# A change to a kernel

A Trainium2 kernel in raw Bass. Each change is traced through the code before it is run; then its result is given, and at the end why.

## The inputs

From the reference program:

~~~python
kernel_name = 'mk_decoder_postln_d2_seqx_r8_69ca25'
~~~

The reference program's inputs, by name, type and shape:

~~~text
x: float32 [4, 256, 256]
ctx_512: float32 [4, 256, 64]
L0_attn_w_q: float32 [256, 2048]
L0_attn_b_q: float32 [2048]
L0_attn_w_k: float32 [256, 2048]
L0_attn_b_k: float32 [2048]
L0_attn_w_v: float32 [256, 2048]
L0_attn_b_v: float32 [2048]
L0_attn_w_o: float32 [2048, 256]
L0_attn_b_o: float32 [256]
L0_xattn_Wq: float32 [64, 64]
L0_xattn_Wk: float32 [64, 64]
L0_xattn_gamma_raw: float32 []
L0_ffn_weight: float32 [256, 256]
L0_ffn_scale: float32 [256]
L0_ffn_expert_masks: float32 [32, 256, 256]
L0_ffn_router_w: float32 [32, 256]
L1_attn_Wq: float32 [256, 2048]
L1_attn_Wk: float32 [256, 512]
L1_attn_Wv: float32 [256, 512]
L1_attn_Wo: float32 [2048, 256]
L1_attn_head_scale: float32 [1, 16, 1, 1]
L1_xattn_W_k: float32 [64, 64]
L1_xattn_b_k: float32 [64]
L1_xattn_ln_gamma: float32 [256]
L1_xattn_ln_beta: float32 [256]
L1_ffn_w_router: float32 [256, 16]
L1_ffn_we1: float32 [16, 256, 128]
L1_ffn_we3: float32 [16, 256, 128]
L1_ffn_we2: float32 [16, 128, 256]
L1_ffn_ws1: float32 [256, 512]
L1_ffn_ws3: float32 [256, 512]
L1_ffn_ws2: float32 [512, 256]
~~~

## The kernel

This version passes the check below. Parts that the changes do not touch are left out, as marked.

~~~python
import concourse.bass as bass
from concourse import mybir
from contextlib import ExitStack
F32 = mybir.dt.float32
F32R = mybir.dt.float32r
BF16 = mybir.dt.bfloat16
ALU = mybir.AluOpType
ACT = mybir.ActivationFunctionType
AX = mybir.AxisListType
P = 128
B, T, D = 4, 256, 256
NT = B * T // P
KC = D // P
NTOK = B * T
HALF = NTOK // 2
BANK = 512
HEADS, DH = 16, 128
GROUP = 4
GROUPS = HEADS // GROUP
SCALE = DH ** -0.5
DC = 64
EPS = 1e-5
EXPERTS0 = 32
EXPERTS1, HID, TOPK = 16, 128, 4
SHARED = 512 // HID
KEEP = int(T * 0.3)
HALF_BLOCK = DH // 2
class Count:
    def __init__(self, sem):
        self.sem, self.base, self.n = sem, 0, 0
    def inc(self, instruction):
        instruction.then_inc(self.sem, 1)
        self.n += 1
        return self.base + self.n
    def enter(self, i, per_turn):
        self.entry, self.per_turn = self.base + self.n, per_turn
        self.base, self.n = self.entry + i * per_turn, 0
    def leave(self, turns):
        assert self.n == self.per_turn, (self.n, self.per_turn)
        self.base, self.n = self.entry + turns * self.per_turn, 0
    @property
    def now(self):
        return self.base + self.n
def f32(ap):
    return ap.bitcast(F32)
class Chip:
    pass
def decoder(nc, a, out, upto=99):
    with ExitStack() as ctx:
        c = Chip()
        c.nc, c.a, c.out = nc, a, out
        c.sem = lambda name: ctx.enter_context(nc.semaphore(name))
        sb = lambda name, shape, dt=F32: ctx.enter_context(nc.sbuf_tensor(name, shape, dt))
        c.banks = [ctx.enter_context(nc.psum_tensor(f"bank{i}", [P, BANK], F32)) for i in range(8)]
# ... lines 55 to 63 left out
        c.bias_t = sb("bias_t", [P, 3 * HEADS])
# ... lines 65 to 80 left out
def dump(c):
    nc = c.nc
    s = c.sem("s_dump")
    with nc.Block() as block:
        @block.sync
        def _(sp):
            sp.dma_start(c.out.rearrange("b (t p) d -> p (b t) d", p=P), c.x[:]).then_inc(s, 16)
            sp.wait_ge(s, 16)
def mm3(nc, out, l_hi, l_lo, r_hi, r_lo, start, stop):
    nc.tensor.matmul(out, l_hi, r_hi, start=start, stop=False)
    nc.tensor.matmul(out, l_hi, r_lo, start=False, stop=False)
    return nc.tensor.matmul(out, l_lo, r_hi, start=False, stop=stop)
ROW_BO, ROW_SCALE, ROW_GAMMA, ROW_BETA, ROW_BK = range(5)
def setup(c):
    nc, a = c.nc, c.a
    with ExitStack() as ctx:
        sb = lambda name, shape, dt=F32: ctx.enter_context(nc.sbuf_tensor(name, shape, dt))
# ... lines 98 to 117 left out
        with nc.Block() as block:
            @block.sync
            def _(sp):
# ... lines 121 to 126 left out
                for i, n in enumerate(("b_q", "b_k", "b_v")):
                    sp.dma_start(bias_nat[i * HEADS:(i + 1) * HEADS], a[f"L0_attn_{n}"].rearrange("(h d) -> h d", d=DH)).then_inc(s_w, 16)
                sp.dma_start(c.x[:], a["x"].rearrange("b (t p) d -> p (b t) d", p=P)).then_inc(s_x, 16)
                sp.dma_start(causal_f[:], a["causal"]).then_inc(s_bias, 16)
# ... lines 131 to 264 left out
            def _(pool):
                own = Count(s_pool)
                pool.wait_ge(s_bias, 64)
                n = own.inc(nc.gpsimd.tensor_scalar(w0b[:], w0[:], 2.0, 1.0, ALU.mult, ALU.min))
                pool.wait_ge(s_pool, n)
                n = own.inc(nc.gpsimd.tensor_scalar(w0[:], w0b[:], -1.0, 12582912.0, ALU.max, ALU.add))
                pool.wait_ge(s_pool, n)
                nc.gpsimd.tensor_scalar(c.tern[:], w0[:], -12582912.0, None, ALU.add)
                pool.wait_ge(s_rows, 6 * 16)
                pool.wait_ge(s_tr, 7)
                nc.gpsimd.tensor_tensor(c.x[:], c.x[:], c.rows[:, ROW_BO].unsqueeze(1).broadcast_to([P, NT, D]), ALU.add)
def attention(c, layer):
    nc, a = c.nc, c.a
    rope = layer == 1
    names = [f"L0_attn_w_{n}" for n in "qkvo"] if not rope else [f"L1_attn_W{n}" for n in "qkvo"]
    w_q, w_k, w_v = (a[n].rearrange("(k p) n -> p k n", p=P) for n in names[:3])
    w_o = a[names[3]].rearrange("(h d) n -> d h n", d=DH)
    KVC = DH if rope else GROUP * DH
    KH = KVC // DH
    def units(h):
        if rope and h % GROUP:
            return [("q", 0), ("q", 1)]
        return [("k", 0), ("k", 1), ("q", 0), ("q", 1)]
    PROJ_TO = [sum(len(units(i)) for i in range(h)) for h in range(GROUP + 1)]
    PROJ = PROJ_TO[-1]
    VU = 2 if rope else NT
    OU = NT // 2
    RING = 3
    first, n = {}, 0
    for h in range(1, GROUP + 1):
        first["proj", h + 1] = n
        n += len(units(h + 1))
        first["pv", h - 1] = n
        n += 2
    first["v"], first["o"] = n, n + VU
    U = n + VU + OU
    assert U % RING == 0
    BEFORE = U - first["proj", GROUP]
    def number(g, step, u):
        return g * U + (BEFORE + first[step] + u)
    def ring_bank(step, u):
        return c.banks[5 + (BEFORE + first[step] + u) % RING]
    def taken(g, step, u):
        return number(g, step, u) + (RING + 1)
    with ExitStack() as ctx:
        sb = lambda name, shape, dt=F32: ctx.enter_context(nc.sbuf_tensor(f"a{layer}_{name}", shape, dt))
# ... lines 311 to 316 left out
        queries, keys, vals = sb("queries", [DH, NTOK]), sb("keys", [DH, NTOK]), sb("vals", [P, NT, KVC])
        probs = [sb(f"probs{i}", [P, 3, BANK]) for i in range(2)]
        probs_t = sb("probs_t", [P, 3 * BANK])
        attended = sb("attended", [DH, NTOK])
        ot_hi, ot_lo = sb("ot_hi", [DH, GROUP, NTOK], F32R), sb("ot_lo", [DH, GROUP, NTOK], F32R)
        peak, neg_peak = sb("peak", [P, NT]), sb("neg_peak", [P, NT])
        row_sum, row_inv = sb("row_sum", [P, 2, NT]), sb("row_inv", [P, 2, NT])
        if rope:
            cos, sin = sb("cos", [P, T]), sb("sin", [P, T])
            scale_row = sb("scale_row", [P, HEADS])
            along, across = (sb(n, [P, 2, HALF]) for n in ("along", "across"))
        else:
            work = [sb(f"work{i}", [P, T]) for i in range(2)]
            top8 = sb("top8", [P, 8])
        S = lambda name: c.sem(f"a{layer}_{name}")
        s_raw = {n: S(f"raw_{n}") for n in "qkvo"}
        s_table = S("table")
        s_split_proj, s_split_v, s_split_o = S("split_proj"), S("split_v"), S("split_o")
        s_pool = S("pool")
        s_proj, s_v, s_pv, s_o = S("proj"), S("v"), S("pv"), S("o")
        s_taken = S("taken")
        s_ot_hi, s_ot_lo = S("ot_hi"), S("ot_lo")
        s_rope = S("rope")
        s_scores, s_peak, s_exp, s_norm = S("scores"), S("peak"), S("exp"), S("norm")
        s_pt, s_pt_free = S("pt"), S("pt_free")
        s_dve = S("dve")
        def scores_bank(b, q):
            return (0, b * P, P) if q == 0 else (1 + b // 2, (b % 2) * T, T)
        def proj_index(g, h, u):
            return (g + h // GROUP) * PROJ + (PROJ_TO[h % GROUP] + u)
        with nc.Block() as block:
            @block.sync
            def _(sp):
                def load(n, dst, src, g):
                    width = {"q": GROUP * DH, "k": KVC, "v": KVC, "o": GROUP}[n]
                    part = src[:, bass.ds(g * GROUP, GROUP)] if n == "o" else src[:, :, bass.ds(g * width, width)]
                    sp.dma_start(dst[:], part).then_inc(s_raw[n], 16)
                for n, dst, src in (("q", raw_q, w_q), ("k", raw_k, w_k), ("v", raw_v, w_v), ("o", raw_o, w_o)):
                    load(n, dst, src, 0)
                if rope:
                    sp.dma_start(cos[:], a["cos"]).then_inc(s_table, 16)
                    sp.dma_start(sin[:], a["sin"]).then_inc(s_table, 16)
                    sp.dma_start(scale_row[:], a["L1_attn_head_scale"].rearrange("a h b c -> (a h b c)").partition_broadcast(P)).then_inc(s_table, 16)
                with sp.Fori(0, GROUPS - 1) as g:
                    sp.wait_ge(s_split_v, g + 1)
# ... lines 362 to 368 left out
            def _(pool):
                own = Count(s_pool)
                pool.sem_inc(s_ot_lo, 2)
                def split(parts, done):
                    for hi, lo, raw in parts:
                        n = own.inc(nc.gpsimd.tensor_tensor(hi, raw, c.one[:].unsqueeze(1).broadcast_to(list(raw.shape)), ALU.mult))
                    pool.wait_ge(s_pool, n)
                    for hi, lo, raw in parts:
                        last = nc.gpsimd.tensor_tensor(lo, raw, f32(hi), ALU.subtract)
                    last.then_inc(done, 1)
                def split_proj(g, h):
                    pool.wait_ge(s_raw["q"], (g + h // GROUP) * 16 + 16)
                    pool.wait_ge(s_proj, proj_index(g, h, len(units(h))))
                    s = slice((h % GROUP) * DH, (h % GROUP + 1) * DH)
                    parts = [(wq_hi[:, :, s], wq_lo[:, :, s], raw_q[:, :, s])]
                    if ("k", 0) in units(h):
                        pool.wait_ge(s_raw["k"], (g + h // GROUP) * 16 + 16)
                        s = slice((h % KH) * DH, (h % KH + 1) * DH)
                        parts.append((wk_hi[:, :, s], wk_lo[:, :, s], raw_k[:, :, s]))
                    split(parts, s_split_proj)
                def split_v(g):
                    pool.wait_ge(s_raw["v"], g * 16 + 16)
                    pool.wait_ge(s_v, g * VU + VU)
                    split([(wv_hi[:], wv_lo[:], raw_v[:])], s_split_v)
                def split_o(g):
                    pool.wait_ge(s_raw["o"], g * 16 + 16)
                    pool.wait_ge(s_o, g * OU + OU)
                    split([(wo_hi[:], wo_lo[:], raw_o[:])], s_split_o)
                def rotate(g, h):
                    for u, (what, half) in enumerate(units(h) if rope else ()):
                        dst = (queries if what == "q" else keys)[:, half * HALF:(half + 1) * HALF]
                        pool.wait_ge(s_taken, taken(g, ("proj", h), u))
                        nc.gpsimd.tensor_tensor(dst, along[:, u % 2], across[:, u % 2], ALU.add).then_inc(s_rope, 1)
                def low(g, h):
                    for half in range(2):
                        pool.wait_ge(s_ot_hi, g * (2 * GROUP) + (2 * h + half + 1))
                        cols = slice(half * HALF, (half + 1) * HALF)
                        nc.gpsimd.tensor_tensor(ot_lo[:, h, cols], attended[:, cols], f32(ot_hi[:, h, cols]), ALU.subtract).then_inc(s_ot_lo, 1)
                def turn(g, more):
                    split_proj(g, 3)
                    rotate(g, 2)
                    low(g, 0)
                    if more:
                        split_proj(g, 4)
                    rotate(g, 3)
                    low(g, 1)
                    if more:
                        split_v(g + 1)
                        split_proj(g, 5)
                        rotate(g, 4)
                    low(g, 2)
                    split_o(g)
                    if more:
                        rotate(g, 5)
                    low(g, 3)
                    if more:
                        split_proj(g, 6)
# ... lines 426 to 437 left out
            def _(pe):
# ... lines 439 to 441 left out
                def claim(g, step, u):
                    pe.wait_ge(s_taken, number(g, step, u) + 1)
                    return ring_bank(step, u)
                def proj(g, h):
                    pe.wait_ge(s_split_proj, g * GROUP + (h + 1))
                    for u, (what, half) in enumerate(units(h)):
                        bank = claim(g, ("proj", h), u)
                        hi, lo = (wq_hi, wq_lo) if what == "q" else (wk_hi, wk_lo)
                        s = (h % (GROUP if what == "q" else KH)) * DH
                        cols = slice(half * HALF, (half + 1) * HALF)
                        for k in range(KC):
                            last = mm3(nc, bank[:], hi[:, k, s:s + DH], lo[:, k, s:s + DH], c.xt_hi[:, k, cols], c.xt_lo[:, k, cols], k == 0, k == KC - 1)
                        last.then_inc(s_proj, 1)
                def values(g):
                    pe.wait_ge(s_split_v, g + 2)
                    per = NT // VU
                    for u in range(VU):
                        bank = claim(g, "v", u)
                        for i in range(per):
                            t = u * per + i
                            cols = slice(t * P, (t + 1) * P)
                            for k in range(KC):
                                last = mm3(nc, bank[:, i * KVC:(i + 1) * KVC], c.xt_hi[:, k, cols], c.xt_lo[:, k, cols], wv_hi[:, k], wv_lo[:, k],
                                           k == 0, k == KC - 1)
                        last.then_inc(s_v, 1)
                def scores(g, h):
                    if rope:
                        pe.wait_ge(s_rope, proj_index(g, h, len(units(h))))
                    elif h > 1:
                        pe.wait_ge(s_taken, taken(g, ("proj", h), len(units(h)) - 1))
                    else:
                        pe.wait_ge(s_taken, taken(g, ("proj", GROUP + 1), len(units(h)) - 1) - U)
                    pe.wait_ge(s_exp, g * (GROUP * NT) + (h + 1) * NT)
                    for q in range(2):
                        for b in range(B):
                            i, at, width = scores_bank(b, q)
                            out = c.banks[i][:, at:at + width]
                            rows = slice(b * T + q * P, b * T + (q + 1) * P)
                            nc.tensor.matmul(out, queries[:, rows], keys[:, b * T:b * T + width], start=True, stop=False)
                            last = nc.tensor.matmul(out[:, width - P:], c.ident_bf[:], c.causal[:], start=False, stop=True)
                            if at + width == BANK:
                                last.then_inc(s_scores, 1)
                def transposes(g, h):
                    for slot in range(3 * B):
                        b, j = slot // 3, slot % 3
                        bank = 3 + (3 * h + slot // 4) % 2
                        if slot % 4 == 0:
                            pe.wait_ge(s_pt_free, g * (3 * GROUP) + (3 * h + slot // 4 + 1))
                        if slot % 6 == 0:
                            pe.wait_ge(s_norm, g * (GROUP * 3) + (h * 3 + b // 2 + 2))
                        i, at, width = scores_bank(b, min(j, 1))
                        at += P if j == 2 else 0
                        last = nc.tensor.transpose(c.banks[bank][:, slot % 4 * P:(slot % 4 + 1) * P], probs[h % 2][:, i, at:at + P], c.ident[:])
                        if slot % 4 == 3:
                            last.then_inc(s_pt, 1)
                def pv(g, h):
                    if h == 0:
                        pe.wait_ge(s_taken, taken(g, "v", VU - 1) - U)
                    for half in range(2):
                        bank = claim(g, ("pv", h), half)
                        for i in range(2):
                            b = 2 * half + i
                            pe.wait_ge(s_pt_free, g * (3 * GROUP) + (3 * h + (3 * b + 2) // 4 + 1 + 2))
                            at = 3 * b * P
                            s = slice((h % KH) * DH, (h % KH + 1) * DH)
                            out = bank[:, i * T:(i + 1) * T]
                            nc.tensor.matmul(out, vals[:, 2 * b, s], probs_t[:, at:at + T], start=True, stop=False)
                            last = nc.tensor.matmul(out[:, P:], vals[:, 2 * b + 1, s], probs_t[:, at + T:at + T + P], start=False, stop=True)
                        last.then_inc(s_pv, 1)
                def output(g):
                    pe.wait_ge(s_split_o, g + 1)
                    pe.wait_ge(s_ot_lo, g * (2 * GROUP) + (2 * GROUP + 2))
                    for u in range(OU):
                        bank = claim(g, "o", u)
                        for i in range(2):
                            cols = slice((2 * u + i) * P, (2 * u + i + 1) * P)
                            for h in range(GROUP):
                                last = mm3(nc, bank[:, i * D:(i + 1) * D], ot_hi[:, h, cols], ot_lo[:, h, cols], wo_hi[:, h], wo_lo[:, h],
                                           h == 0, h == GROUP - 1)
                        last.then_inc(s_o, 1)
                def turn(g, more):
                    for h in range(1, GROUP + 1):
                        if more or h < GROUP:
                            scores(g, h)
                        transposes(g, h - 1)
                        if more or h + 1 < GROUP:
                            proj(g, h + 1)
                        pv(g, h - 1)
                    if more:
                        values(g)
                    output(g)
                proj(-1, GROUP)
                scores(-1, GROUP)
                proj(-1, GROUP + 1)
                values(-1)
                with pe.Fori(0, GROUPS - 1) as g:
                    turn(g, True)
                turn(GROUPS - 1, False)
            @block.scalar
            def _(act):
                act.sem_inc(s_exp, NT)
                act.sem_inc(s_pt_free, 2)
                def exps(g, h):
                    for q in range(2):
                        for b in range(B):
                            i, at, width = scores_bank(b, q)
                            if at == 0:
                                act.wait_ge(s_peak, g * (3 * GROUP) + (3 * h + i + 1))
                            n = q * B + b
                            nc.scalar.activation(probs[h % 2][:, i, at:at + width], c.banks[i][:, at:at + width], ACT.Exp, bias=neg_peak[:, n:n + 1],
                                                 scale=SCALE, accum_out=row_sum[:, h % 2, n:n + 1]).then_inc(s_exp, 1)
                def pt(g, h):
                    for i in range(3):
                        act.wait_ge(s_pt, g * (3 * GROUP) + (3 * h + i + 1))
                        nc.scalar.activation(probs_t[:, i * BANK:(i + 1) * BANK], c.banks[3 + (3 * h + i) % 2][:], ACT.Copy).then_inc(s_pt_free, 1)
                def high(g, h):
                    for half in range(2):
                        act.wait_ge(s_taken, taken(g, ("pv", h), half))
                        cols = slice(half * HALF, (half + 1) * HALF)
                        nc.scalar.activation(ot_hi[:, h, cols], attended[:, cols], ACT.Copy).then_inc(s_ot_hi, 1)
                def turn(g, more):
                    for h in range(1, GROUP + 1):
                        pt(g, h - 1)
                        if more or h < GROUP:
                            exps(g, h)
                        high(g, h - 1)
                exps(-1, GROUP)
                with act.Fori(0, GROUPS - 1) as g:
                    turn(g, True)
                turn(GROUPS - 1, False)
            @block.vector
            def _(dve):
                own = Count(s_dve)
                dve.sem_inc(s_taken, RING)
                def proj(g, h, u):
                    n = proj_index(g, h, u)
                    what, half = units(h)[u]
                    cols = slice(half * HALF, (half + 1) * HALF)
                    bank = ring_bank(("proj", h), u)
                    dve.wait_ge(s_proj, n + (PROJ + 1))
                    if rope:
                        two = lambda ap: ap.rearrange("p (b t) -> p b t", b=2)
                        many = lambda ap, size: ap.unsqueeze(1).broadcast_to([size, 2, T])
                        if not (isinstance(n, int) and n < 2):
                            dve.wait_ge(s_rope, n - 1)
                        nc.vector.tensor_tensor(two(along[:, u % 2]), two(bank[:]), many(cos[:], P), ALU.mult)
                        for to, at in ((0, HALF_BLOCK), (HALF_BLOCK, 0)):
                            last = nc.vector.tensor_tensor(two(across[to:to + HALF_BLOCK, u % 2]), two(bank[at:at + HALF_BLOCK]),
                                                           many(sin[at:at + HALF_BLOCK], HALF_BLOCK), ALU.mult)
                        last.then_inc(s_taken, 1)
                    else:
                        head = g * GROUP + (h + (0 if what == "q" else HEADS))
                        nc.vector.tensor_scalar((queries if what == "q" else keys)[:, cols], bank[:], c.bias_t[:, bass.ds(head, 1)], None,
                                                ALU.add).then_inc(s_taken, 1)
                def values(g, u):
                    per = NT // VU
                    dve.wait_ge(s_v, g * VU + (2 * VU + u + 1))
                    nc.vector.tensor_copy(vals[:, u * per:(u + 1) * per].rearrange("p t n -> p (t n)"), ring_bank("v", u)[:]).then_inc(s_taken, 1)
                def rows_of(i):
                    return (0, B) if i == 0 else (B + 2 * (i - 1), 2)
                def peaks(g, h):
                    for i in range(3):
                        dve.wait_ge(s_scores, g * (3 * GROUP) + (3 * h + i + 1))
                        n, rows = rows_of(i)
                        done = own.inc(nc.vector.tensor_reduce(peak[:, n:n + rows], c.banks[i][:].rearrange("p (r k) -> p r k", r=rows), AX.X, ALU.max))
                        dve.wait_ge(s_dve, done)
                        nc.vector.tensor_scalar(neg_peak[:, n:n + rows], peak[:, n:n + rows], -SCALE, None, ALU.mult).then_inc(s_peak, 1)
                def norm(g, h, i):
                    n, rows = rows_of(i)
                    dve.wait_ge(s_exp, g * (GROUP * NT) + ((h + 1) * NT + n + rows))
                    done = own.inc(nc.vector.reciprocal(row_inv[:, h % 2, n:n + rows], row_sum[:, h % 2, n:n + rows]))
                    dve.wait_ge(s_dve, done)
                    width = BANK // rows
                    for r in range(rows):
                        part = probs[h % 2][:, i, r * width:(r + 1) * width]
                        last = nc.vector.tensor_scalar(part, part, row_inv[:, h % 2, n + r:n + r + 1], None, ALU.mult)
                    last.then_inc(s_norm, 1)
                def pv(g, h):
                    for half in range(2):
                        dve.wait_ge(s_pv, g * (2 * GROUP) + (2 * h + half + 1))
                        dve.wait_ge(s_ot_lo, g * (2 * GROUP) + (2 * h + half + 1))
                        if rope:
                            factor, op = scale_row[:, bass.ds(g * GROUP + h, 1)], ALU.mult
                        else:
                            factor, op = c.bias_t[:, bass.ds(g * GROUP + (h + 2 * HEADS), 1)], ALU.add
                        nc.vector.tensor_scalar(attended[:, half * HALF:(half + 1) * HALF], ring_bank(("pv", h), half)[:], factor, None, op).then_inc(s_taken, 1)
                def output(g, u):
                    dve.wait_ge(s_o, g * OU + (OU + u + 1))
                    rows = c.x[:, 2 * u:2 * u + 2].rearrange("p t n -> p (t n)")
                    nc.vector.tensor_tensor(rows, rows, ring_bank("o", u)[:], ALU.add).then_inc(s_taken, 1)
                def skip(g, step, count):
                    dve.wait_ge(s_taken, number(g, step, 0) + RING)
                    dve.sem_inc(s_taken, count)
                ROUNDS = -(-KEEP // 8)
                def threshold(tile, begin, end):
                    if rope:
                        return
                    if begin == 0:
                        nc.vector.tensor_copy(work[0][:], c.sim[:, bass.ds(tile, 1)].rearrange("p t n -> p (t n)"))
                    for op in range(begin, end):
                        r = op // 2
                        dve.drain()
                        if op % 2 == 0:
                            nc.vector.max(top8[:], work[r % 2][:])
                        elif r < ROUNDS - 1:
                            nc.vector.match_replace(work[1 - r % 2][:], top8[:], work[r % 2][:], -3e38)
                        else:
                            nc.vector.tensor_copy(c.thr[:, bass.ds(tile, 1)], top8[:, (KEEP - 1) % 8:(KEEP - 1) % 8 + 1])
                PART = 2 * ROUNDS // GROUP
                def step(g, h, more):
                    peaks(g, h)
                    threshold(g * 2, (h - 1) * PART, h * PART)
                    count = len(units(h + 1)) if more or h + 1 < GROUP else 0
                    for u in range(count):
                        proj(g, h + 1, u)
                        if u >= count - 3 and count > 2:
                            norm(g, h, u - (count - 3))
                    if count <= 2:
                        for i in range(3):
                            norm(g, h, i)
                def turn(g, more):
                    for h in range(1, GROUP + 1):
                        if more or h < GROUP:
                            step(g, h, more)
                        if not more and h + 1 >= GROUP:
                            skip(g, ("proj", h + 1), len(units(h + 1)))
                        pv(g, h - 1)
                    per = 2 * ROUNDS // (VU + OU)
                    if more:
                        for u in range(VU):
                            values(g, u)
                            threshold(g * 2 + 1, u, u + 1)
                    else:
                        skip(g, "v", VU)
                        threshold(g * 2, 3 * PART, 4 * PART)
                    for u in range(OU):
                        output(g, u)
                        if more:
                            threshold(g * 2 + 1, VU + u * 3, VU + u * 3 + 3)
                if rope:
                    dve.wait_ge(s_table, 48)
                for u in range(len(units(GROUP))):
                    proj(-1, GROUP, u)
                peaks(-1, GROUP)
                skip(-1, ("pv", GROUP - 2), 2)
                for u in range(len(units(GROUP + 1))):
                    proj(-1, GROUP + 1, u)
                for i in range(3):
                    norm(-1, GROUP, i)
                skip(-1, ("pv", GROUP - 1), 2)
                for u in range(VU):
                    values(-1, u)
# ... lines 694 to 702 left out
class Norm:
    def __init__(self, c, name, sb):
        self.c, self.nc = c, c.nc
        self.stats, self.mv = sb(f"{name}_stats", [P, NT, 6]), sb(f"{name}_mv", [P, NT, 2])
        self.shifted, self.rstd = sb(f"{name}_shifted", [P, NT]), sb(f"{name}_rstd", [P, NT])
        self.s_var, self.s_eps, self.s_rstd = (c.sem(f"{name}_{n}") for n in ("var", "eps", "rstd"))
    def moments(self, dve, tiles):
        for t in range(NT):
            self.nc.vector.bn_stats(self.stats[:, t], tiles(t))
        dve.drain()
        for t in range(NT):
            last = self.nc.vector.bn_aggr(self.mv[:, t], self.stats[:, t])
        last.then_inc(self.s_var, 1)
    def root(self, pool, factor=1.0, eps=EPS):
        pool.wait_ge(self.s_var, 1)
        self.nc.gpsimd.tensor_scalar(self.shifted[:], self.mv[:, :, 1], factor, eps, ALU.mult, ALU.add).then_inc(self.s_eps, 1)
        pool.wait_ge(self.s_eps, 1)
        self.nc.gpsimd.tensor_tensor(self.rstd[:], self.shifted[:], self.c.half_neg[:], ALU.pow).then_inc(self.s_rstd, 1)
    def apply(self, dve, t, dst, src):
        if t == 0:
            dve.wait_ge(self.s_rstd, 1)
        return self.nc.vector.tensor_scalar(dst, src, self.mv[:, t, 0:1], self.rstd[:, t:t + 1], ALU.subtract, ALU.mult)
class Transposed:
    def __init__(self, c, name):
        self.c, self.nc = c, c.nc
        self.s_tr, self.s_hi, self.s_lo = (c.sem(f"{name}_{n}") for n in ("tr", "hi", "lo"))
        self.order = [(h, k) for h in range(2) for k in range(KC)]
    def pe(self, pe, s_ready, per_half):
        for n, (h, k) in enumerate(self.order):
            pe.wait_ge(s_ready, per_half * (h + 1))
            for t in range(4):
                last = self.nc.tensor.transpose(self.c.banks[4 + n][:, t * P:(t + 1) * P], self.c.x[:, 4 * h + t, k * P:(k + 1) * P], self.c.ident[:])
            last.then_inc(self.s_tr, 1)
    def act(self, act):
        for n, (h, k) in enumerate(self.order):
            act.wait_ge(self.s_tr, n + 1)
            self.nc.scalar.activation(self.c.xt_hi[:, k, h * HALF:(h + 1) * HALF], self.c.banks[4 + n][:], ACT.Copy).then_inc(self.s_hi, 1)
    def dve(self, dve):
        for n, (h, k) in enumerate(self.order):
            dve.wait_ge(self.s_hi, n + 1)
            cols = slice(h * HALF, (h + 1) * HALF)
            self.nc.vector.tensor_tensor(self.c.xt_lo[:, k, cols], self.c.banks[4 + n][:], f32(self.c.xt_hi[:, k, cols]), ALU.subtract).then_inc(self.s_lo, 1)
    def wait(self, pe, half=1):
        pe.wait_ge(self.s_lo, KC * (half + 1))
def route(c, out, w_hi, w_lo, experts):
    for t in range(NT):
        cols = slice(t * P, (t + 1) * P)
        for k in range(KC):
            last = mm3(c.nc, out[:, t * experts:(t + 1) * experts], c.xt_hi[:, k, cols], c.xt_lo[:, k, cols], w_hi[:, k], w_lo[:, k], k == 0, k == KC - 1)
    return last
def graph_and_masked_experts(c, upto):
    nc, a = c.nc, c.a
    PAIRS = EXPERTS0 // 2
    RING = 4
    with ExitStack() as ctx:
        sb = lambda name, shape, dt=F32: ctx.enter_context(nc.sbuf_tensor(f"b_{name}", shape, dt))
# ... lines 759 to 771 left out
        S = lambda name: c.sem(f"b_{name}")
# ... lines 773 to 778 left out
        def raw_of(pair):
            masks = a["L0_ffn_expert_masks"].rearrange("(n e) (k p) i -> n p e k i", e=2, p=P)
            return masks[bass.ds(pair, 1)].rearrange("n p e k i -> p (n e) k i")
        with nc.Block() as block:
            @block.sync
            def _(sp):
                sp.dma_start(numbers[:], a["numbers"]).then_inc(s_numbers, 16)
                def load(i, j):
                    pair = i * 2 + j
                    sp.wait_ge(s_masked, pair + 1)
                    for e in range(2):
                        sp.dma_start(raw[j][:, e], a["L0_ffn_expert_masks"][bass.ds(pair * 2 + e, 1)].rearrange("n (k p) i -> p (n k) i", p=P)).then_inc(s_raw[j], 16)
                with sp.Fori(0, PAIRS // 2) as i:
                    load(i, 0)
                    load(i, 1)
# ... lines 794 to 801 left out
                def mask(i, j):
                    pair = i * 2 + j
                    pool.wait_ge(s_raw[j], i * 32 + 32)
                    pool.wait_ge(s_turned, pair + 1)
                    wide = c.tern[:].unsqueeze(1).broadcast_to([P, 2, KC, D])
                    nc.gpsimd.tensor_tensor(masked[j][:], raw[j][:], wide, ALU.mult).then_inc(s_masked, 1)
# ... lines 808 to 825 left out
                def turn(i, j):
                    pair = i * 2 + j
                    pe.wait_ge(s_masked, pair + 3)
                    pe.wait_ge(s_w, pair + 1)
                    bank = c.banks[6 + j][:].bitcast(BF16)
                    for k in range(KC):
                        for e in range(2):
                            for o in range(KC):
                                at = k * 2 * D + e * D + o * P
                                last = nc.tensor.transpose(bank[:, at:at + P], masked[j][:, e, o, k * P:(k + 1) * P], c.ident_bf[:])
                    last.then_inc(s_turned, 1)
                def products(i, j):
                    pair = i * 2 + j
                    pe.wait_ge(s_w, pair + 3)
                    for t in range(NT):
                        pe.wait_ge(s_used, i * (2 * NT) + (j * NT + t + 1))
                        out = c.banks[t % RING][:]
                        cols = slice(t * P, (t + 1) * P)
                        for k in range(KC):
                            nc.tensor.matmul(out, c.xt_hi[:, k, cols], w[j][:, k], start=k == 0, stop=False)
                            last = nc.tensor.matmul(out, c.xt_lo[:, k, cols], w[j][:, k], start=False, stop=k == KC - 1)
                        last.then_inc(s_out, 1)
# ... lines 848 to 860 left out
            def _(act):
                act.sem_inc(s_w, 2)
                nc.scalar.activation(gate_in[:], c.sim[:], ACT.Tanh, scale=0.5).then_inc(s_tanh, 1)
                turned2.act(act)
                act.wait_ge(s_above, 1)
                nc.scalar.activation(likely[:], above[:], ACT.Exp).then_inc(s_likely, 1)
                def weights(i, j):
                    pair = i * 2 + j
                    act.wait_ge(s_turned, pair + 3)
                    act.wait_ge(s_out, i * (2 * NT) + (j * NT + NT))
                    nc.scalar.activation(w[j][:].rearrange("p k n -> p (k n)"), c.banks[6 + j][:].bitcast(BF16), ACT.Copy).then_inc(s_w, 1)
                with act.Fori(0, PAIRS // 2) as i:
                    weights(i, 0)
# ... lines 874 to 876 left out
            def _(dve):
# ... lines 878 to 891 left out
                dve.drain()
                nc.vector.tensor_scalar(mixed[:], mixed[:], quarter[:], None, ALU.mult).then_inc(s_mixed, 1)
                for t in range(NT):
                    norm1.apply(dve, t, c.x[:, t], c.x[:, t])
# ... lines 896 to 929 left out
                def add(i, j):
                    for t in range(NT):
                        dve.wait_ge(s_out, i * (2 * NT) + (2 * NT + j * NT + t + 1))
                        for e in range(2):
                            g = flat[:, bass.ds(i * 4 + (t * EXPERTS0 + 2 * j + e), 1)]
                            last = nc.vector.scalar_tensor_tensor(acc[e][:, t], c.banks[t % RING][:, e * D:(e + 1) * D], g, acc[e][:, t], ALU.mult, ALU.add)
                        last.then_inc(s_used, 1)
# ... lines 937 to 950 left out
def cross_and_experts(c, upto):
    nc, a = c.nc, c.a
    PIECES = EXPERTS1 + SHARED
    OUT = NT // 2
    with ExitStack() as ctx:
        sb = lambda name, shape, dt=F32: ctx.enter_context(nc.sbuf_tensor(f"d_{name}", shape, dt))
# ... lines 957 to 964 left out
        best, more, same, room = sb("best", [P, NT, 8]), sb("more", [P, NT, EXPERTS1]), sb("same", [P, NT, EXPERTS1]), sb("room", [P, NT])
# ... lines 966 to 973 left out
        S = lambda name: c.sem(f"d_{name}")
        s_wr, s_wr_hi, s_wr_lo = S("wr"), S("wr_hi"), S("wr_lo")
        s_norm4, s_ot, s_ot_hi, s_ot_lo = S("norm4"), S("ot"), S("ot_hi"), S("ot_lo")
# ... lines 977 to 983 left out
        with nc.Block() as block:
# ... lines 985 to 987 left out
                def load(j, done, first, third, second):
                    sp.wait_ge(s_split_up, done)
                    sp.dma_start(raw[j][:, 0].rearrange("p (k n) -> p k n", k=KC), first).then_inc(s_raw_up[j], 16)
                    sp.dma_start(raw[j][:, 1].rearrange("p (k n) -> p k n", k=KC), third).then_inc(s_raw_up[j], 16)
                    sp.wait_ge(s_split_down, done)
                    sp.dma_start(raw[j][:, 2], second).then_inc(s_raw_down[j], 16)
# ... lines 994 to 1006 left out
            def _(pool):
# ... lines 1008 to 1012 left out
                pool.wait_ge(norm_s.s_rstd, 1)
                nc.gpsimd.tensor_scalar(rstd16[:], norm_s.rstd[:], 1.0 / 16, None, ALU.mult).then_inc(s_rstd16, 1)
                norm5.root(pool)
                def split(j, part, done):
                    width = part.stop - part.start
                    n = own.inc(nc.gpsimd.tensor_tensor(w_hi[j][:, part], raw[j][:, part], c.one[:].unsqueeze(1).broadcast_to([P, width, D]), ALU.mult))
                    pool.wait_ge(s_pool, n)
                    nc.gpsimd.tensor_tensor(w_lo[j][:, part], raw[j][:, part], f32(w_hi[j][:, part]), ALU.subtract).then_inc(done, 1)
                def split_up(i, j):
                    pool.wait_ge(s_raw_up[j], i * 32 + 32)
                    pool.wait_ge(s_up, i * 8 + (4 * j + 4))
                    split(j, slice(0, 2), s_split_up)
                def split_down(i, j):
                    pool.wait_ge(s_raw_down[j], i * 16 + 16)
                    pool.wait_ge(s_out, i * (2 * OUT) + (j + 1) * OUT)
                    split(j, slice(2, 3), s_split_down)
                def low(i, j):
                    for half in range(2):
                        pool.wait_ge(s_h_hi, i * 4 + (2 * j + half + 1))
                        cols = slice(half * HALF, (half + 1) * HALF)
                        nc.gpsimd.tensor_tensor(h_lo[j][:, cols], act_full[j][:, cols], f32(h_hi[j][:, cols]), ALU.subtract).then_inc(s_h_lo, 1)
                def turn(i, more):
                    split_up(i, 1)
                    low(i, 0)
                    split_down(i, 0)
                    if more:
                        split_up(i + 1, 0)
                    low(i, 1)
                    split_down(i, 1)
# ... lines 1042 to 1049 left out
            def _(pe):
# ... lines 1051 to 1061 left out
                for b in range(B):
                    pe.wait_ge(s_ot_lo, b // 2 + 1)
                    if b == 2:
                        pe.wait_ge(s_ot_lo, 2)
                    bank = c.banks[(2, 3, 0, 1)[b]]
                    keys = slice(b * T, (b + 1) * T)
# ... lines 1068 to 1076 left out
                def up(i, j):
                    piece = i * 2 + j
                    pe.wait_ge(s_split_up, piece + 3)
                    for half in range(2):
                        pe.wait_ge(s_h, piece * 2 + (half + 1))
                        cols = slice(half * HALF, (half + 1) * HALF)
                        for n in range(2):
                            for k in range(KC):
                                s = slice(k * HID, (k + 1) * HID)
                                last = mm3(nc, c.banks[2 * half + n][:], w_hi[j][:, n, s], w_lo[j][:, n, s], c.xt_hi[:, k, cols], c.xt_lo[:, k, cols],
                                           k == 0, k == KC - 1)
                            last.then_inc(s_up, 1)
                def down(i, j):
                    pe.wait_ge(s_h_lo, i * 4 + (2 * j + 2))
                    pe.wait_ge(s_split_down, i * 2 + (j + 3))
                    for u in range(OUT):
                        pe.wait_ge(s_used, i * (2 * OUT) + (j * OUT + u + 1))
                        for t in range(2):
                            cols = slice((2 * u + t) * P, (2 * u + t + 1) * P)
                            last = mm3(nc, c.banks[4 + u][:, t * D:(t + 1) * D], h_hi[j][:, cols], h_lo[j][:, cols], w_hi[j][:, 2], w_lo[j][:, 2], True, True)
                        last.then_inc(s_out, 1)
# ... lines 1098 to 1108 left out
            def _(act):
                act.wait_ge(s_wr, 16)
                nc.scalar.activation(wr_hi[:], wr[:], ACT.Copy).then_inc(s_wr_hi, 1)
                turned4.act(act)
                for h in range(2):
                    act.wait_ge(s_ot, h + 1)
                    nc.scalar.activation(ot_hi[:, h * HALF:(h + 1) * HALF], c.banks[h][0:DC], ACT.Copy).then_inc(s_ot_hi, 1)
                for t in range(NT):
                    act.wait_ge(s_peak, 1)
                    nc.scalar.activation(probs[:, t], scores[:, t], ACT.Exp, bias=peak[:, t:t + 1], accum_out=row_sum[:, t:t + 1]).then_inc(s_exp, 1)
                turned5.act(act)
                act.wait_ge(s_above, 1)
                nc.scalar.activation(likely[:], above[:], ACT.Exp).then_inc(s_likely, 1)
                def hidden(i, j):
                    for half in range(2):
                        act.wait_ge(s_up, i * 8 + (8 + 4 * j + 2 * half + 1))
                        act.wait_ge(s_h, i * 4 + (2 * j + half + 1))
                        nc.scalar.activation(silu[:, half], c.banks[2 * half][:], ACT.Silu).then_inc(s_silu, 1)
                        act.wait_ge(s_h, i * 4 + (2 * j + half + 3))
                        cols = slice(half * HALF, (half + 1) * HALF)
                        nc.scalar.activation(h_hi[j][:, cols], act_full[j][:, cols], ACT.Copy).then_inc(s_h_hi, 1)
                nc.scalar.activation(primed[:], c.one[:], ACT.Silu)
                with act.Fori(0, PIECES // 2) as i:
# ... lines 1132 to 1134 left out
            def _(dve):
# ... lines 1136 to 1143 left out
                for h in range(2):
                    dve.wait_ge(s_ot_hi, h + 1)
                    cols = slice(h * HALF, (h + 1) * HALF)
                    nc.vector.tensor_tensor(ot_lo[:, cols], c.banks[h][0:DC], f32(ot_hi[:, cols]), ALU.subtract).then_inc(s_ot_lo, 1)
                tile = lambda t: c.banks[(2, 3, 0, 1)[t // 2]][:, (t % 2) * T:(t % 2 + 1) * T]
                dve.wait_ge(s_sim, B)
# ... lines 1150 to 1161 left out
                dve.drain()
                nc.vector.tensor_scalar(peak[:], peak[:], -1.0, None, ALU.mult).then_inc(s_peak, 1)
                dve.wait_ge(s_exp, NT)
                nc.vector.reciprocal(row_inv[:], row_sum[:])
# ... lines 1166 to 1214 left out
                def hidden(i, j):
                    for half in range(2):
                        dve.wait_ge(s_silu, i * 4 + (2 * j + half + 1))
                        dve.wait_ge(s_up, i * 8 + (8 + 4 * j + 2 * half + 2))
                        cols = slice(half * HALF, (half + 1) * HALF)
                        nc.vector.tensor_tensor(act_full[j][:, cols], silu[:, half], c.banks[2 * half + 1][:], ALU.mult).then_inc(s_h, 1)
                def add(i, j):
                    for u in range(OUT):
                        dve.wait_ge(s_out, i * (2 * OUT) + (2 * OUT + j * OUT + u + 1))
                        for t in range(2 * u, 2 * u + 2):
                            g = flat[:, bass.ds(i * 2 + (t * PIECES + j), 1)]
                            last = nc.vector.scalar_tensor_tensor(c.x[:, t], c.banks[4 + u][:, (t % 2) * D:(t % 2 + 1) * D], g, c.x[:, t], ALU.mult, ALU.add)
                        last.then_inc(s_used, 1)
# ... lines 1228 to 1240 left out
_INS = ['x', 'ctx_512', 'L0_attn_w_q', 'L0_attn_b_q', 'L0_attn_w_k', 'L0_attn_b_k', 'L0_attn_w_v', 'L0_attn_b_v',
# ... lines 1242 to 1245 left out
def constants():
    import numpy as np
    freq = (1.0 / np.float32(10000.0) ** (np.arange(0, DH, 2, dtype=np.float32) / np.float32(DH))).astype(np.float32)
    angle = np.arange(T, dtype=np.float32)[None, :] * freq[:, None]
    cos, sin = np.cos(angle).astype(np.float32), np.sin(angle).astype(np.float32)
    return {
        "ident": np.eye(P, dtype=np.float32),
        "causal": np.triu(np.full((P, P), -1e30, np.float32), 1),
        "numbers": np.tile(np.arange(EXPERTS0, dtype=np.float32), (P, NT, 1)),
        "cos": np.concatenate([cos, cos]),
        "sin": np.concatenate([sin, -sin]),
    }
UPTO = 99
def kernel(**inputs):
# ... lines 1260 to 1264 left out
    for name, value in [(n, inputs[n]) for n in _INS] + list(constants().items()):
# ... lines 1266 to 1269 left out
        args[name] = nc.dram_tensor(f"in_{name}_dram", v.shape, mybir.dt.from_np(v.dtype), kind="ExternalInput").ap()
    out = nc.dram_tensor("out_0_dram", (B, T, D), F32, kind="ExternalOutput").ap()
# ... lines 1272 to 1275 left out
~~~

## The check

Each version is built for the chip and then run in the instruction-level simulator with its race detector on. The run must end, and the outputs must be finite and agree with the reference within bounds. A version can fail by a data race, a semaphore race, a deadlock, NaN or inf, wrong values, a read of memory that it has not written, or a refusal by the build. The simulator fills memory that was never written with NaN and refuses most reads of bytes that still belong to an earlier tile.

## Change 1, to the kernel above

~~~diff
--- before.py
+++ after.py
@@ -335,7 +335,9 @@
         s_pool = S("pool")
         s_proj, s_v, s_pv, s_o = S("proj"), S("v"), S("pv"), S("o")
         s_taken = S("taken")
+        s_attended = S("attended")
         s_ot_hi, s_ot_lo = S("ot_hi"), S("ot_lo")
+        s_seen = S("seen")
         s_rope = S("rope")
         s_scores, s_peak, s_exp, s_norm = S("scores"), S("peak"), S("exp"), S("norm")
         s_pt, s_pt_free = S("pt"), S("pt_free")
@@ -523,9 +525,9 @@
                     for h in range(1, GROUP + 1):
                         if more or h < GROUP:
                             scores(g, h)
-                        transposes(g, h - 1)
                         if more or h + 1 < GROUP:
                             proj(g, h + 1)
+                        transposes(g, h - 1)
                         pv(g, h - 1)
                     if more:
                         values(g)
@@ -554,17 +556,30 @@
                     for i in range(3):
                         act.wait_ge(s_pt, g * (3 * GROUP) + (3 * h + i + 1))
                         nc.scalar.activation(probs_t[:, i * BANK:(i + 1) * BANK], c.banks[3 + (3 * h + i) % 2][:], ACT.Copy).then_inc(s_pt_free, 1)
-                def high(g, h):
+                def pv(g, h):
                     for half in range(2):
-                        act.wait_ge(s_taken, taken(g, ("pv", h), half))
+                        n = g * (2 * GROUP) + (2 * h + half)
+                        act.wait_ge(s_pv, n + 1)
+                        act.wait_ge(s_ot_lo, n + 1)
+                        act.sem_inc(s_seen, 1)
+                        dst, src = attended[:, half * HALF:(half + 1) * HALF], ring_bank(("pv", h), half)[:]
+                        if rope:
+                            last = nc.scalar.activation(dst, src, ACT.Copy, scale=scale_row[:, bass.ds(g * GROUP + h, 1)])
+                        else:
+                            last = nc.scalar.activation(dst, src, ACT.Identity, bias=c.bias_t[:, bass.ds(g * GROUP + (h + 2 * HEADS), 1)])
+                        last.then_inc(s_attended, 1)
+                    for half in range(2):
+                        act.wait_ge(s_attended, g * (2 * GROUP) + (2 * h + half + 1))
                         cols = slice(half * HALF, (half + 1) * HALF)
                         nc.scalar.activation(ot_hi[:, h, cols], attended[:, cols], ACT.Copy).then_inc(s_ot_hi, 1)
                 def turn(g, more):
                     for h in range(1, GROUP + 1):
-                        pt(g, h - 1)
                         if more or h < GROUP:
                             exps(g, h)
-                        high(g, h - 1)
+                        pt(g, h - 1)
+                        pv(g, h - 1)
+                if rope:
+                    act.wait_ge(s_table, 48)
                 exps(-1, GROUP)
                 with act.Fori(0, GROUPS - 1) as g:
                     turn(g, True)
@@ -617,14 +632,10 @@
                         last = nc.vector.tensor_scalar(part, part, row_inv[:, h % 2, n + r:n + r + 1], None, ALU.mult)
                     last.then_inc(s_norm, 1)
                 def pv(g, h):
+                    dve.wait_ge(s_taken, number(g, ("pv", h), 0) + RING)
                     for half in range(2):
-                        dve.wait_ge(s_pv, g * (2 * GROUP) + (2 * h + half + 1))
-                        dve.wait_ge(s_ot_lo, g * (2 * GROUP) + (2 * h + half + 1))
-                        if rope:
-                            factor, op = scale_row[:, bass.ds(g * GROUP + h, 1)], ALU.mult
-                        else:
-                            factor, op = c.bias_t[:, bass.ds(g * GROUP + (h + 2 * HEADS), 1)], ALU.add
-                        nc.vector.tensor_scalar(attended[:, half * HALF:(half + 1) * HALF], ring_bank(("pv", h), half)[:], factor, None, op).then_inc(s_taken, 1)
+                        dve.wait_ge(s_attended, g * (2 * GROUP) + (2 * h + half + 1))
+                        dve.sem_inc(s_taken, 1)
                 def output(g, u):
                     dve.wait_ge(s_o, g * OU + (OU + u + 1))
                     rows = c.x[:, 2 * u:2 * u + 2].rearrange("p t n -> p (t n)")
@@ -651,14 +662,18 @@
                 def step(g, h, more):
                     peaks(g, h)
                     threshold(g * 2, (h - 1) * PART, h * PART)
-                    count = len(units(h + 1)) if more or h + 1 < GROUP else 0
-                    for u in range(count):
-                        proj(g, h + 1, u)
-                        if u >= count - 3 and count > 2:
-                            norm(g, h, u - (count - 3))
-                    if count <= 2:
-                        for i in range(3):
-                            norm(g, h, i)
+                    parts = 0
+                    if rope:
+                        norm(g, h, 0)
+                        parts = 1
+                    if more or h + 1 < GROUP:
+                        for u in range(len(units(h + 1))):
+                            proj(g, h + 1, u)
+                            if u and parts < 3:
+                                norm(g, h, parts)
+                                parts += 1
+                    for i in range(parts, 3):
+                        norm(g, h, i)
                 def turn(g, more):
                     for h in range(1, GROUP + 1):
                         if more or h < GROUP:
~~~

### Trace

1. The hunks, in order.
- Two new semaphores, `s_attended` and `s_seen`.
- PE `turn`: `proj(g, h + 1)` moves ahead of `transposes(g, h - 1)`; ring banks 5 to 7, banks 3 and 4.
- ACT: `high` becomes `pv`, which reads the pv ring bank and writes `attended` and `ot_hi`; it touches `s_pv`, `s_ot_lo`, `s_seen`, `s_attended`. The order becomes `exps`, `pt`, `pv`. A wait on `s_table` is added.
- DVE `pv`: only waits and `dve.sem_inc(s_taken, 1)`.
- DVE `step`: `norm` calls are placed earlier among the `proj` calls.

2. Constants. Layer 0: every head has 4 units, `first` gives proj2=0, pv0=4, proj3=6, pv1=10, proj4=12, pv2=16, proj5=18, pv3=22, v=24, o=32, U=36, BEFORE=24. Layer 1: proj2=0, pv0=2, proj3=4, pv1=6, proj4=8 (4 units), pv2=12, proj5=14, pv3=16, v=18, o=20, U=24, BEFORE=16. `s_taken` starts at 3, so a value of n+4 means unit n is released.

3. Does DVE `pv` keep `s_taken` in unit order? Layer 0, g=0, h=0: `number` = 24+4 = 28, the wait is `s_taken >= 31`, reached when proj units 24..27 complete. Then `s_attended >= 1` gives 32 and `>= 2` gives 33. The next claims are proj3 units 30, 31, 32, needing 31, 32, 33. Unit 31 uses bank 5+31%3 = 6, the bank of unit 28, and 32 arrives only after the ACT read that carries `.then_inc(s_attended, 1)`. Last turn, g=3: pv2 is number 108+40 = 148. The skip of proj4 waits for 144+3 = 147 and adds 4, giving 151, which equals 148+3. The skip of proj5 waits for 153, gives 157, and pv3 waits for 154+3 = 157. The count stays exact.

4. ACT `pv` values. At g=0, h=0, half 0: `s_pv >= 1`, `s_ot_lo >= 1`, met by `pool.sem_inc(s_ot_lo, 2)`. At h=1, half 0: n=2, `s_ot_lo >= 3`, the first `low`, which is the last reader of `attended[:, 0:512]`. That `low` waited on `s_ot_hi >= 1`, so ACT's earlier read is finished too. Last: n=31, `s_pv >= 32`, `s_ot_lo >= 32`. The same-engine read for `ot_hi` waits on `s_attended >= 2h+half+1`, attached to the writing instruction. Closed.

5. `s_seen` is incremented 32 times per layer and no printed line waits on it, so it has no wait to race with.

6. Operands. ACT reads a [128, 512] fp32 PSUM bank and writes fp32 SBUF. The Trainium skill, "ScalarE: Activation LUTs", states that scale and bias may be [128,1] per-partition pointers and that copy and identity sit in every table set. `scale_row` comes by DMA on `s_table`, and `act.wait_ge(s_table, 48)` covers all three loads. `c.bias_t` is written in `setup`, in lines left out. Whether the builder takes a pointer `scale` with `ACT.Copy`, and a `bass.ds` register offset on it: the Trainium skill does not say.

7. Deadlock on the new orders? For head h the PE runs scores(h), proj(h+1), transposes(h-1), pv(h-1). DVE runs peaks(h), projs with norms(h), pv(h-1). ACT runs exps(h), pt(h-1), pv(h-1). Layer 0, h=1: PE proj2 claims 25..28; the last needs DVE's unit 24, which follows peaks(1). DVE `norm(g,1,0)` waits `s_exp >= 2*8+4`; ACT exps(1) now comes first and needs only `s_peak`. Transposes(0) need `s_norm >= 2, 3` from the prologue. PE pv0 claims 29, 30 from proj units 25, 26. h=2: scores(2) waits `taken` = 27+4 = 31 and `s_exp >= 24`. PE proj3 claims 31..34: 32 and 33 come from DVE pv(0), which needs ACT pv(0), which needs PE pv(0), already issued. Layer 1: `norm(g,h,0)` before the projs needs exps(h) only, and the `s_rope` wait depends on `rotate` and `low`, whose inputs come from the earlier step or, at u=2 and u=3 of the four-unit head, from DVE's own units u=0 and u=1. No cycle.

8. `s_norm` counts: with 4 units, layer 0 gives parts 0, 1, 2 at u=1, 2, 3. Layer 1 with 2 units gives part 0, part 1 at u=1, part 2 in the tail loop. Three per head in order, so `h * 3 + b // 2 + 2` keeps its meaning.

9. What did the old ACT order give? `exps(g,h)` writes `probs[h % 2]`, last read by PE transposes(h-2), and `row_sum[:, h % 2]`. ACT ran pt(h-2), with `s_pt >= 3(h-2)+3`, in the earlier step, and those transposes waited on all three norms of h-2. Across turns, exps(g+1,1) follows pt(g,3). Still ordered. `pt(h-1)` overwrites `probs_t`, read by PE pv(h-2); ACT pv(h-2) waited `s_pv` for both halves before it.

10. `neg_peak` is single-buffered: DVE writes it for head h after `s_scores`, and scores(h) waited `s_exp >= (h+1)*8`, all exps of h-1. PE rewrites banks 0..2 under the same wait, and exps waited on `s_peak`. Unchanged and closed.

11. `queries` and `keys`: DVE proj(h+1) (or pool `rotate` via `s_taken`) writes after `s_proj`, and scores(h) precedes it on PE; DVE also passed `s_scores >= 3h+3` in peaks(h). Direct wait, closed.

12. `ot_hi` rewritten in turn g+1 against PE `output(g)`, which reads it. The old `high` waited on `s_taken`; now ACT waits `s_pv >= 8(g+1)+1`, incremented by a matmul issued after `output(g)`. The Trainium skill, "TensorE: Matmul & The Clock Gate", states that matmuls start and end in program order, so those reads are done. Pool's `ot_lo` write follows `s_ot_hi`. Pool's read of `ot_hi` from turn g is covered, since n+1 at (g+1,h,half) exceeds the increment index 8g+2h+half+3.

13. Bank collisions. ACT reads pv bank m while DVE could read units m-1, m-2 (other ring banks) or m+3, which PE fills only after release. The earlier user m-3 was released before PE's claim, and ACT follows through `s_pv`. The Trainium skill, "PSUM — Partial Sum Buffer", forbids two engines in one bank at once; none share here.

14. Semaphore race on `dve.sem_inc(s_taken, 1)`? It is a sequencer increment, so earlier engine increments must have landed; the exact wait of step 3 forces that. Later DVE increments are issued after it, and the following `values`, `proj` and `output` need `s_v`, `s_proj`, `s_o`. In layer 1 `rotate(g,2)` waits 16+0+4 = 20, a proj increment that lands before the pv wait of 18+3 = 21 passes. Every value has one source.

15. Weighing. Counts agree, no cycle appears, and each moved access has an ordering wait. The values are the same operations on ACT: x+bias and x*scale. The riskiest new access is ACT's read of the pv ring bank, released by `dve.wait_ge(s_attended, ...)` ahead of `dve.sem_inc(s_taken, 1)`. The remaining doubt is a refusal of `ACT.Copy` with a register-offset pointer scale. The forecast is a pass.

Verdict before the run: it passes the check (chance of passing: 72 in 100).

### Result

The version passed the check.

## Why change 1 passed

A near version failed with a semaphore race:

~~~text
SemaphoreRace: Pool (I-3930) waits for semaphore $183 a1_taken >= 31, which can be met by DVE (I-5645) (incremented it to 31) and also by DVE (I-5649) (incremented it to 32): on hardware the wait may pass after either.
~~~

From that version to this one:

~~~diff
--- before.py
+++ after.py
@@ -633,4 +633,5 @@
                     last.then_inc(s_norm, 1)
                 def pv(g, h):
+                    dve.wait_ge(s_taken, number(g, ("pv", h), 0) + RING)
                     for half in range(2):
                         dve.wait_ge(s_attended, g * (2 * GROUP) + (2 * h + half + 1))
~~~

The weak place is `dve.sem_inc(s_taken, 1)` in DVE `pv`. The Trainium skill, "PSUM — Partial Sum Buffer", states that an increment made on the sequencer can fire while earlier engine instructions are still in flight. `s_taken` also counts increments attached to DVE instructions, so the two kinds can swap. The line `dve.wait_ge(s_taken, number(g, ("pv", h), 0) + RING)` holds the sequencer until every earlier unit is released.

The near version lacks that line. In layer 1, BEFORE is 16 and proj4 starts at 8, so `rotate(0, 4)` at u=3 waits for 16+8+3+4 = 31, the value in the message. By the count, the increment to 31 (I-5645) releases unit 27 and is the last `tensor_tensor` of `proj(0, 4, 3)`, and the increment to 32 (I-5649) is the first `sem_inc` of `pv(0, 2)`. If the `sem_inc` lands first, Pool passes 31 while `across[:, 1]` is still being written (not run on a chip). With the line, `pv(0, 2)` waits for 28+3 = 31 first.

The earlier value 21 was likely spared because a `norm`, with its wait on `s_dve`, follows the last unit of proj2. In proj4 the norms end at u=2. The older `skip` already carried the same kind of wait.

The trace in hindsight. One line of step 1 is too wide: the `norm` calls move earlier in layer 1 only, and in layer 0 they stay at u=1, 2, 3 as before. Steps 3 and 14 decided it: they named the sequencer increment and the exact wait ahead of it. Step 14 tested only `rotate(g,2)` at u=0 (20 against 21), and step 8 left out the four-unit head of layer 1, which is where the near version broke, at 31. Step 6 rested on left-out lines for the writer of `c.bias_t`. The result settles that the build accepts `ACT.Copy` with a `bass.ds` pointer scale and that the simulator's values agree; behaviour on the chip is not run.

To carry over. When a change replaces an instruction-attached increment with a bare `sem_inc` on a semaphore that the same engine's instructions also increment, check that it is ordered after the preceding increments, for example by a wait for their exact count, or after every wait that those increments are meant to meet. Test the trip where an incrementing instruction comes directly before it.
